# Scratch-tile slot assignment in the row-preparation prologue of a fused pre-LayerNorm GNN layer that uses a Winograd-style block product

A Trainium2 kernel in Tile, reviewed for correctness before it was run.

## The reference

~~~python
import numpy as np
import jax
import jax.numpy as jnp
def _softmax(x, axis=-1):
    return jax.nn.softmax(x, axis=axis)
def _gelu(x):
    return jax.nn.gelu(x, approximate=True)
def _silu(x):
    return jax.nn.silu(x)
def _sigmoid(x):
    return jax.nn.sigmoid(x)
def _layernorm(x, axis=-1, eps=1e-5):
    m = jnp.mean(x, axis=axis, keepdims=True)
    v = jnp.var(x, axis=axis, keepdims=True)
    return (x - m) / jnp.sqrt(v + eps)
def _scatter_add(tgt, idx, src, axis=0):
    return tgt.at[idx].add(src)
def _segment_sum(src, seg, n):
    return jax.ops.segment_sum(src, seg, n)
kernel_name = 'mk_adj_preln_d1_adj_768_5037e4'
def setup_inputs(seed: int = 0):
    np.random.seed(seed)
    _w = jnp.asarray
    def _rec_inputs():
        import jax
        import jax.numpy as jnp
        _gk = jax.random.key(seed)
        x = -0.001003 + 1 * jax.random.normal(jax.random.fold_in(_gk, 1), (64, 256, 768), jnp.float32)
        _a = jax.random.bernoulli(jax.random.fold_in(_gk, 2), 0.015625, (64, 256, 256))
        adj = _a.astype(jnp.int32)
        return x, adj
    x, adj = _rec_inputs()
    def _L0_gnn_setup():
        import jax, jax.numpy as jnp
        import numpy as np
        B, L, H = (8, 256, 768)
        R = 128
        NUM_REL = 80
        NUM_BASE = NUM_REL // 2
        key = jax.random.key(seed)
        ks = jax.random.split(key, 12)
        s = 0.02
        E = jax.random.normal(ks[3], (NUM_REL, R), jnp.float32) * s
        E = E.at[0].set(0.0)
        return {'hidden_states': jax.random.normal(ks[0], (B, L, H), jnp.float32), 'heads': jax.random.randint(ks[1], (B, L, L), 0, 2), 'rels': jax.random.randint(ks[2], (B, L, L), 0, NUM_BASE), 'E': E, 'Wadj': jax.random.normal(ks[4], (H, H), jnp.float32) * s, 'badj': jnp.zeros((H,), jnp.float32), 'Wrev': jax.random.normal(ks[5], (H, H), jnp.float32) * s, 'brev': jnp.zeros((H,), jnp.float32), 'Wself': jax.random.normal(ks[6], (H, H), jnp.float32) * s, 'bself': jnp.zeros((H,), jnp.float32), 'Wr': jax.random.normal(ks[7], (H, R), jnp.float32) * s, 'br': jnp.zeros((H,), jnp.float32), 'Wrr': jax.random.normal(ks[8], (H, R), jnp.float32) * s, 'brr': jnp.zeros((H,), jnp.float32)}
    _L0_gnn_all = _L0_gnn_setup()
    _L0_gnn_in = {k: v for k, v in _L0_gnn_all.items() if k in ('E', 'Wadj', 'badj', 'Wrev', 'brev', 'Wself', 'bself', 'Wr', 'br', 'Wrr', 'brr', )}
    del _L0_gnn_all
    return {
        "x": x,
        "adj": adj,
        "L0_gnn_E": _L0_gnn_in["E"],
        "L0_gnn_Wadj": _L0_gnn_in["Wadj"],
        "L0_gnn_badj": _L0_gnn_in["badj"],
        "L0_gnn_Wrev": _L0_gnn_in["Wrev"],
        "L0_gnn_brev": _L0_gnn_in["brev"],
        "L0_gnn_Wself": _L0_gnn_in["Wself"],
        "L0_gnn_bself": _L0_gnn_in["bself"],
        "L0_gnn_Wr": _L0_gnn_in["Wr"],
        "L0_gnn_br": _L0_gnn_in["br"],
        "L0_gnn_Wrr": _L0_gnn_in["Wrr"],
        "L0_gnn_brr": _L0_gnn_in["brr"],
    }
def reference(x, adj, L0_gnn_E, L0_gnn_Wadj, L0_gnn_badj, L0_gnn_Wrev, L0_gnn_brev, L0_gnn_Wself, L0_gnn_bself, L0_gnn_Wr, L0_gnn_br, L0_gnn_Wrr, L0_gnn_brr):
    import jax
    import jax.numpy as jnp
    def _L0_gnn_ref(hidden_states, heads, rels, E, Wadj, badj, Wrev, brev, Wself, bself, Wr, br, Wrr, brr):
        import jax, jax.numpy as jnp
        import numpy as np
        B, L, H = (8, 256, 768)
        R = 128
        NUM_REL = 80
        NUM_BASE = NUM_REL // 2
        hs = hidden_states
        adj = heads.astype(hs.dtype)
        radj = jnp.swapaxes(adj, 1, 2)
        deg = adj.sum(-1)
        rdeg = radj.sum(-1)
        deg_c = jnp.where(deg > 0, deg, 1.0)
        rdeg_c = jnp.where(rdeg > 0, rdeg, 1.0)
        ctx = jnp.matmul(adj, hs @ Wadj.T + badj) / deg_c[..., None]
        ctx = ctx + jnp.matmul(radj, hs @ Wrev.T + brev) / rdeg_c[..., None]
        ctx = ctx + hs @ Wself.T + bself
        agg = jnp.einsum('bij,bijr->bir', adj, E[rels])
        rel = agg @ Wr.T + br * deg[..., None]
        rr = jnp.swapaxes(rels, 1, 2) + NUM_BASE
        rr = jnp.where(rr > NUM_BASE, rr, 0)
        ragg = jnp.einsum('bij,bijr->bir', radj, E[rr])
        rel = rel + ragg @ Wrr.T + brr * rdeg[..., None]
        return ctx + rel
    h = jnp.maximum(_layernorm(x, axis=-1), 0.0)
    x = x + _L0_gnn_ref(h, adj, adj, L0_gnn_E, L0_gnn_Wadj, L0_gnn_badj, L0_gnn_Wrev, L0_gnn_brev, L0_gnn_Wself, L0_gnn_bself, L0_gnn_Wr, L0_gnn_br, L0_gnn_Wrr, L0_gnn_brr)
    return x
~~~

## The kernel before

This version deadlocked:

~~~text
DeadlockException: Deadlock detected!
Tile pick_130 (needed by I-131, InstMemset from kernel.py::92) is waiting for a slot of tag 'xT' of pool 'pool1' (bufs=1); all of that tag's slots are held by xT_0_108.
If the tiles on a line above must be live at the same time, raise bufs= for their tag or give some of them another tag.
  line 449, in kernel: with _tile.TileContext(nc) as tc:
~~~

~~~python
from contextlib import ExitStack
import concourse.bass as bass
import concourse.tile as tile
from concourse import mybir
from concourse.bass import ts
from concourse.masks import make_identity
from concourse._compat import with_exitstack
F32 = mybir.dt.float32
F32R = mybir.dt.float32r
BF16 = mybir.dt.bfloat16
I32 = mybir.dt.int32
AF = mybir.ActivationFunctionType
ALU = mybir.AluOpType
AX = mybir.AxisListType
P = 128
EPS = 1e-5
MEAN, RSTD, RDEG, RRDEG = 8, 9, 10, 11
@with_exitstack
def kernel_body(
    ctx: ExitStack,
    tc: tile.TileContext,
    x: bass.AP,
    x_t: bass.AP,
    adj: bass.AP,
    e_t: bass.AP,
    wadj_t: bass.AP,
    wrev_t: bass.AP,
    wself_t: bass.AP,
    wr_t: bass.AP,
    wrr_t: bass.AP,
    bias: bass.AP,
    out: bass.AP,
):
    nc = tc.nc
    B, L, H = x.shape
    NREL = e_t.shape[1]
    NBASE = NREL // 2
    C = L // P
    F = H // P
    FH = F // 2
    HO = H // 2
    NROW = 5
    x_v = x.rearrange("b (c p) d -> b p c d", p=P)
    xt_v = x_t.rearrange("b (f p) i -> b p f i", p=P)
    adj_v = adj.rearrange("b (c p) s j -> b p c s j", p=P)
    out_v = out.rearrange("b (c p) d -> b p c d", p=P)
    const = ctx.enter_context(tc.tile_pool(name="const", bufs=1))
    ident = const.tile([P, P], F32, name="ident")
    make_identity(nc, ident)
    ones = const.tile([P, 1], F32, name="ones")
    nc.vector.memset(ones, 1.0)
    half = const.tile([P, C], F32, name="half")
    nc.vector.memset(half, -0.5)
    others = const.tile([P, B], F32, name="others")
    flag = const.tile([1, 1], I32, name="flag")
    def main_path(main: ExitStack):
        pool1 = main.enter_context(tc.tile_pool(name="pool1", bufs=1))
        pool2 = main.enter_context(tc.tile_pool(name="pool2", bufs=2))
        pool3 = main.enter_context(tc.tile_pool(name="pool3", bufs=3))
        dram = main.enter_context(tc.tile_pool(name="dram", bufs=3, space=bass.MemoryType.DRAM))
        ps2 = main.enter_context(tc.tile_pool(name="ps2", bufs=2, space=bass.MemoryType.PSUM))
        ps1 = main.enter_context(tc.tile_pool(name="ps1", bufs=1, space=bass.MemoryType.PSUM))
        w11, w21, w22, t1, t2, t3, t4 = (
            pool1.tile([P, FH, 3, HO], F32, name=n) for n in ("w11", "w21", "w22", "t1", "t2", "t3", "t4")
        )
        rows = pool1.tile([P, 4, HO], F32R, name="rows")
        tok = [pool1.tile([P, C, NROW], F32, name=f"tok{i}") for i in range(2)]
        cols = [pool1.tile([P, C, 64], F32, name=f"cols{i}") for i in range(2)]
        def load_weights():
            def block(t, k, n):
                for s, w in enumerate((wadj_t, wrev_t, wself_t)):
                    v = w.rearrange("(f p) o -> p f o", p=P)
                    nc.sync.dma_start(t[:, :, s, :], v[:, k * FH : (k + 1) * FH, ts(n, HO)])
            block(w11, 0, 0)
            block(w21, 1, 0)
            block(t3, 0, 1)
            block(w22, 1, 1)
        def combine_weights():
            nc.vector.tensor_sub(t1, t3, w11)
            nc.vector.tensor_sub(t2, w22, t1)
            nc.vector.tensor_sub(t4, w21, t2)
            nc.vector.tensor_sub(t3, w22, t3)
        def prepare_rows():
            eT = pool1.tile([P, NREL], F32, name="eT")
            nc.sync.dma_start(eT, e_t)
            wr = [pool1.tile([P, H], F32, tag=f"hl{k}", name=f"wr{k}") for k in range(2)]
            nc.sync.dma_start(wr[0], wr_t)
            nc.sync.dma_start(wr[1], wrr_t)
            brow = pool3.tile([P, H], F32, tag="x", name="brow")
            nc.vector.memset(brow, 0.0)
            pick = pool1.tile([P, 2, P], F32, tag="xT", name="pick")
            nc.vector.memset(pick, 0.0)
            for q in range(4):
                nc.sync.dma_start(brow[q * 32 : q * 32 + NROW, :], bias)
                nc.vector.tensor_copy(pick[:, 0, q * 32 + 3 : q * 32 + 4], eT[:, 1:2])
                nc.vector.tensor_copy(pick[:, 1, q * 32 + 4 : q * 32 + 5], eT[:, NBASE + 1 : NBASE + 2])
            hi = pool1.tile([P, H], F32R, tag="hx", name="rows_hi")
            for n in range(2):
                pr = ps2.tile([P, 512], F32, tag="pa", name=f"pr{n}")
                for k in range(2):
                    nc.tensor.matmul(pr[:, :HO], pick[:, k, :], wr[k][:, ts(n, HO)], start=(k == 0), stop=(k == 1))
                nc.vector.tensor_add(brow[:, ts(n, HO)], brow[:, ts(n, HO)], pr[:, :HO])
            nc.vector.tensor_copy(hi, brow)
            hi = hi.bitcast(F32)
            nc.vector.tensor_sub(brow, brow, hi)
            nc.vector.tensor_copy(rows, brow[:, :1].unsqueeze(2).to_broadcast([P, 4, HO]))
            for q in range(4):
                at = slice(q * 32, (q + 1) * 32)
                src = (hi if q % 2 == 0 else brow)[at, :]
                zero = pick[at, 0, 16:17].to_broadcast([32, HO])
                c = q // 2
                for k, part in enumerate(((0, 0, 1), (1, 0, 1), (1, 1, 1), None)):
                    if part is None:
                        nc.vector.tensor_scalar(
                            rows[at, k, :], src[:, ts(1, HO)], 1.0 if c == 0 else -1.0, None, op0=ALU.mult
                        )
                    elif part[0] == c:
                        nc.vector.tensor_copy(rows[at, k, :], src[:, ts(part[1], HO)])
                    else:
                        nc.vector.tensor_copy(rows[at, k, :], zero)
        S = [{} for _ in range(B)]
        def load(b):
            s = S[b]
            s["x"] = pool3.tile([P, C, H], F32, tag="x", name=f"x_{b}")
            nc.sync.dma_start(s["x"], x_v[b])
            s["adj"] = pool1.tile([P, C, 2, L], I32, tag="adj", name=f"adj_{b}")
            nc.sync.dma_start(s["adj"], adj_v[b])
            s["xT"] = pool1.tile([P, F, L], F32, tag="xT", name=f"xT_{b}")
            nc.sync.dma_start(s["xT"], xt_v[b])
        def degrees(b):
            s = S[b]
            s["a"] = pool2.tile([P, C, 2, L], F32R, tag="a", name=f"a_{b}")
            for c in range(C):
                for k in range(2):
                    nc.scalar.activation(
                        s["a"][:, c, k, :], s["adj"][:, c, k, :], AF.Copy, accum_out=tok[b % 2][:, c, 4 - k : 5 - k]
                    )
        def statistics(b):
            s = S[b]
            t, v = tok[b % 2], cols[b % 2]
            stats = pool2.tile([P, C, 2, 6], F32, tag="stats", name=f"stats_{b}")
            for c in range(C):
                for n in range(2):
                    nc.vector.bn_stats(stats[:, c, n, :], s["x"][:, c, ts(n, HO)])
                nc.vector.bn_aggr(v[:, c, MEAN : RSTD + 1], stats[:, c, :, :])
            nc.vector.tensor_scalar(v[:, :, RSTD], v[:, :, RSTD], EPS, None, op0=ALU.add)
            nc.gpsimd.tensor_tensor(v[:, :, RSTD], v[:, :, RSTD], half, op=ALU.pow)
            junk = pool1.tile([P, C, L], BF16, tag="junk", name=f"junk_{b}")
            a = s["adj"][:, :, 1, :]
            nc.vector.scalar_tensor_tensor(
                junk, a, 1.0, a, op0=ALU.is_equal, op1=ALU.not_equal, accum_out=others[:, b : b + 1]
            )
            nc.vector.tensor_scalar(t[:, :, 0:2], t[:, :, 3:5], 0.0, None, op0=ALU.is_gt)
            nc.vector.tensor_scalar(v[:, :, RDEG : RRDEG + 1], t[:, :, 3:5], 1.0, None, op0=ALU.max)
            nc.vector.reciprocal(v[:, :, RDEG : RRDEG + 1], v[:, :, RDEG : RRDEG + 1])
            to = v.rearrange("p c (k r) -> p c k r", k=2)[:, :, :, :NROW]
            nc.vector.tensor_copy(to, t.unsqueeze(2).to_broadcast([P, C, 2, NROW]))
        def spread(b):
            s = S[b]
            v = cols[b % 2]
            pt = ps1.tile([P, P], F32, tag="pt", name=f"pt_{b}")
            nc.tensor.transpose(pt, v.rearrange("p c k -> p (c k)"), ident)
            s["tokT"] = pool2.tile([P, P], F32R, tag="tokT", name=f"tokT_{b}")
            nc.scalar.activation(s["tokT"], pt, AF.Copy)
            line = pool2.tile([P, P], F32, tag="line", name=f"line_{b}")
            nc.scalar.activation(line, pt, AF.Copy)
            d = dram.tile([4, C, P], F32, tag="d", name=f"d_{b}")
            for c in range(C):
                nc.sync.dma_start(d[:, c, :], line[c * 64 + MEAN : c * 64 + RRDEG + 1, :])
            s["row"] = pool1.tile([P, 4, L], F32, tag="row", name=f"row_{b}")
            nc.sync.dma_start(
                s["row"].rearrange("p k i -> p (k i)"), d.rearrange("k c p -> (k c p)").partition_broadcast(P)
            )
        def normalise(b):
            s = S[b]
            v = cols[b % 2]
            s["hi"] = pool1.tile([P, C, H], F32R, tag="hl0", name=f"hi_{b}")
            s["lo"] = pool1.tile([P, C, H], F32R, tag="hl1", name=f"lo_{b}")
            hx = pool1.tile([P, C, H], F32, tag="hx", name=f"hx_{b}")
            for c in range(C):
                rstd = v[:, c, RSTD : RSTD + 1]
                nc.vector.tensor_scalar(
                    hx[:, c, :], s["x"][:, c, :], v[:, c, MEAN : MEAN + 1], 0.0, op0=ALU.subtract, op1=ALU.max
                )
                nc.scalar.activation(s["hi"][:, c, :], hx[:, c, :], AF.Copy, scale=rstd)
                nc.vector.scalar_tensor_tensor(
                    s["lo"][:, c, :], hx[:, c, :], rstd, s["hi"][:, c, :].bitcast(F32), op0=ALU.mult, op1=ALU.subtract
                )
        def new_left(b):
            S[b]["X"] = pool2.tile([P, F, 3, L], F32, tag="X", name=f"X_{b}")
        def self_features(b):
            s = S[b]
            xT, row = s["xT"], s["row"]
            for k, op in ((0, ALU.subtract), (1, ALU.mult)):
                nc.gpsimd.tensor_tensor(xT, xT, row[:, k : k + 1, :].to_broadcast([P, F, L]), op=op)
            nc.scalar.activation(s["X"][:, :, 2, :], xT, AF.Relu)
        def aggregate(b, f):
            s = S[b]
            pa = ps2.tile([P, 512], F32, tag="pa", name=f"pa_{b}_{f}")
            k = 0
            for c in range(C):
                for part in ("hi", "lo"):
                    nc.tensor.matmul(
                        pa, s[part][:, c, ts(f, P)], s["a"][:, c, :, :].rearrange("p s i -> p (s i)"),
                        start=(k == 0), stop=(k == 2 * C - 1),
                    )
                    k += 1
            nc.vector.tensor_mul(
                s["X"][:, f, 0:2, :].rearrange("p s i -> p (s i)"), pa, s["row"][:, 2:4, :].rearrange("p s i -> p (s i)")
            )
        def left(b):
            X = S[b]["X"]
            def block(c, k):
                return X[:, k * FH : (k + 1) * FH, :, ts(c, P)]
            return block(0, 0), block(0, 1), block(1, 0), block(1, 1)
        def combine_left(b):
            s = S[b]
            a11, a12, a21, a22 = left(b)
            s["s1"] = pool1.tile([P, FH, 3, P], F32, tag="s1", name=f"s1_{b}")
            nc.gpsimd.tensor_tensor(s["s1"], a21, a22, op=ALU.add)
            nc.gpsimd.tensor_tensor(a21, a11, a21, op=ALU.subtract)
            nc.gpsimd.tensor_tensor(a11, s["s1"], a11, op=ALU.subtract)
            nc.gpsimd.tensor_tensor(a12, a12, a11, op=ALU.subtract)
        def product(b, ps, l, w, start, stop=True, row=None):
            n = 0
            for f in range(FH):
                for k in range(3):
                    nc.tensor.matmul(
                        ps, l[:, f, k, :], w[:, f, k, :], start=(start and n == 0),
                        stop=(stop and row is None and n == 3 * FH - 1), skip_group_check=not start,
                    )
                    n += 1
            if row is not None:
                nc.tensor.matmul(
                    ps, S[b]["tokT"], rows[:, row, :], start=False, stop=stop, skip_group_check=not start
                )
        def bank(b, name, pool=None):
            return (pool or ps1).tile([P, 512], F32, tag=name, name=f"{name}_{b}")[:, :HO]
        def add_out(b, c, n, ps):
            o = S[b]["x"][:, c, ts(n, HO)]
            nc.vector.tensor_add(o, ps, o)
        def step(t):
            M, A, N = t, t + 1, t + 2
            has_m, has_a, has_n = 0 <= M < B, 0 <= A < B, 0 <= N < B
            if has_n:
                load(N)
            if t == -2:
                load_weights()
                prepare_rows()
                combine_weights()
            if has_a:
                new_left(A)
            if has_m:
                a11, a12, a21, a22 = left(M)
                p1 = bank(M, "p1", ps2)
                product(M, p1, a11, w11, True)
            if has_a:
                aggregate(A, 0)
                aggregate(A, 1)
            if has_m:
                add_out(M, 0, 0, p1)
                combine_left(M)
                p2 = bank(M, "p2")
                product(M, p2, a12, w21, True, row=0)
            if has_a:
                aggregate(A, 2)
                aggregate(A, 3)
                self_features(A)
            if has_n:
                degrees(N)
                statistics(N)
            if has_m:
                add_out(M, 0, 0, p2)
                p4 = bank(M, "p4")
                product(M, p4, a22, t4, True, row=1)
            if has_a:
                aggregate(A, 4)
                aggregate(A, 5)
            if has_m:
                add_out(M, 1, 0, p4)
                p5 = bank(M, "p5")
                product(M, p5, S[M]["s1"], t1, True, row=2)
            if has_n:
                spread(N)
            if has_m:
                add_out(M, 1, 1, p5)
                product(M, p1, a11, t2, False)
                add_out(M, 0, 1, p1)
            if has_n:
                normalise(N)
            if has_m:
                product(M, p5, a12, w22, False, row=3)
                add_out(M, 0, 1, p5)
                product(M, p1, a21, t3, False)
                o = S[M]["x"][:, 1, :].rearrange("p (n o) -> p n o", n=2)
                nc.vector.tensor_add(o, p1.unsqueeze(1).to_broadcast([P, 2, HO]), o)
                nc.sync.dma_start(out_v[M], S[M]["x"])
        for i in range(2):
            nc.vector.memset(tok[i], 1.0)
            nc.vector.memset(cols[i], 0.0)
        for t in range(-2, B):
            step(t)
        total = pool1.tile([P, 1], F32, name="total")
        nc.vector.tensor_reduce(total, others, AX.X, ALU.add)
        pf = ps1.tile([P, P], F32, tag="pt", name="pf")
        nc.tensor.matmul(pf[:1, :1], total, ones[:, :1], start=True, stop=True)
        nc.vector.tensor_copy(flag, pf[:1, :1])
    def general_path(sub: ExitStack):
        pool1 = sub.enter_context(tc.tile_pool(name="g1", bufs=1))
        psum = sub.enter_context(tc.tile_pool(name="gp", bufs=2, space=bass.MemoryType.PSUM))
        w_sb = [pool1.tile([P, F, H], F32, name=f"g_w{i}") for i in range(3)]
        for t, src in zip(w_sb, (wadj_t, wrev_t, wself_t)):
            nc.sync.dma_start(t, src.rearrange("(f p) o -> p f o", p=P))
        brow = pool1.tile([NROW, H], F32, name="g_brow")
        nc.sync.dma_start(brow, bias)
        eT = pool1.tile([P, NREL], F32, name="g_eT")
        nc.sync.dma_start(eT, e_t)
        wide = pool1.tile([P, P], F32, name="g_ones")
        nc.vector.memset(wide, 1.0)
        ew = pool1.tile([NREL, 2, H], F32, name="g_ew")
        for s, src in enumerate((wr_t, wrr_t)):
            w = pool1.tile([P, H], F32, name=f"g_wr{s}")
            nc.sync.dma_start(w, src)
            for n in range(2):
                pe = psum.tile([P, 512], F32, tag="po", name=f"g_pe{s}{n}")
                nc.tensor.matmul(pe[:NREL, :HO], eT, w[:, ts(n, HO)], start=True, stop=True)
                nc.vector.tensor_copy(ew[:, s, ts(n, HO)], pe[:NREL, :HO])
        with tc.For_i(0, B, 1) as b:
            x_sb = pool1.tile([P, C, H], F32, name="g_x")
            nc.sync.dma_start(x_sb, x_v[b])
            adj_sb = pool1.tile([P, C, 2, L], I32, name="g_adj")
            nc.sync.dma_start(adj_sb, adj_v[b])
            val = pool1.tile([P, C, 2, L], F32, name="g_val")
            nc.vector.tensor_copy(val, adj_sb)
            stats = pool1.tile([P, C, 2, 6], F32, name="g_stats")
            mv = pool1.tile([P, C, 2], F32, name="g_mv")
            h = pool1.tile([P, C, H], F32, name="g_h")
            for c in range(C):
                for n in range(2):
                    nc.vector.bn_stats(stats[:, c, n, :], x_sb[:, c, ts(n, HO)])
                nc.vector.bn_aggr(mv[:, c, :], stats[:, c, :, :])
            nc.vector.tensor_scalar(mv[:, :, 1], mv[:, :, 1], EPS, None, op0=ALU.add)
            nc.gpsimd.tensor_tensor(mv[:, :, 1], mv[:, :, 1], half, op=ALU.pow)
            for c in range(C):
                nc.vector.tensor_scalar(
                    h[:, c, :], x_sb[:, c, :], mv[:, c, 0:1], 0.0, op0=ALU.subtract, op1=ALU.max
                )
                nc.vector.tensor_scalar(h[:, c, :], h[:, c, :], mv[:, c, 1:2], None, op0=ALU.mult)
            tok = pool1.tile([P, C, NROW], F32, name="g_tok")
            nc.vector.memset(tok, 1.0)
            for k in range(2):
                nc.vector.tensor_reduce(tok[:, :, 4 - k], val[:, :, k, :], AX.X, ALU.add)
            nc.vector.tensor_scalar(tok[:, :, 0:2], tok[:, :, 3:5], 0.0, None, op0=ALU.is_gt)
            nc.vector.scalar_tensor_tensor(
                tok[:, :, 0:2], tok[:, :, 3:5], 0.0, tok[:, :, 0:2], op0=ALU.min, op1=ALU.add
            )
            tokT = pool1.tile([NROW, L], F32, name="g_tokT")
            for c in range(C):
                pt = psum.tile([P, 512], F32, tag="pt", name=f"g_pt{c}")
                nc.tensor.transpose(pt[:NROW, :P], tok[:, c, :], ident)
                nc.vector.tensor_copy(tokT[:, ts(c, P)], pt[:NROW, :P])
            pd = psum.tile([P, 512], F32, tag="pt", name="g_pd")
            for c in range(C):
                nc.tensor.matmul(
                    pd, wide, val[:, c].rearrange("p s i -> p (s i)"), start=(c == 0), stop=(c == C - 1)
                )
            rdeg = pool1.tile([P, 2 * L], F32, name="g_rdeg")
            nc.vector.tensor_scalar(rdeg, pd, 0.0, None, op0=ALU.is_le)
            nc.vector.scalar_tensor_tensor(rdeg, pd, 0.0, rdeg, op0=ALU.max, op1=ALU.add)
            nc.vector.reciprocal(rdeg, rdeg)
            left = pool1.tile([P, F, 3, L], F32, name="g_left")
            for f in range(F):
                pa = psum.tile([P, 512], F32, tag="pt", name=f"g_pa{f}")
                for c in range(C):
                    nc.tensor.matmul(
                        pa, h[:, c, ts(f, P)], val[:, c].rearrange("p s i -> p (s i)"),
                        start=(c == 0), stop=(c == C - 1),
                    )
                nc.vector.tensor_mul(left[:, f, 0:2, :].rearrange("p s i -> p (s i)"), pa, rdeg)
                ph = psum.tile([P, 512], F32, tag="po", name=f"g_ph{f}")
                for c in range(C):
                    nc.tensor.transpose(ph[:, ts(c, P)], h[:, c, ts(f, P)], ident)
                nc.vector.tensor_copy(left[:, f, 2, :], ph[:, :L])
            junk = pool1.tile([P, L], F32, name="g_junk")
            idx = pool1.tile([P, C, 2, L], F32, name="g_idx")
            for c in range(C):
                fwd, ifwd = val[:, c, 1, :], idx[:, c, 1, :]
                rev, irev = val[:, c, 0, :], idx[:, c, 0, :]
                nc.vector.tensor_scalar(ifwd, fwd, 0.0, float(NREL), op0=ALU.is_lt, op1=ALU.mult)
                nc.vector.tensor_add(ifwd, ifwd, fwd)
                nc.vector.tensor_scalar(ifwd, ifwd, 0.0, float(NREL - 1), op0=ALU.max, op1=ALU.min)
                nc.vector.tensor_scalar(irev, rev, float(NBASE), float(NREL - 1), op0=ALU.add, op1=ALU.min)
                nc.vector.scalar_tensor_tensor(irev, rev, 0.0, irev, op0=ALU.is_gt, op1=ALU.mult)
            sums = pool1.tile([P, NREL], F32, name="g_sums")
            sumsT = pool1.tile([NREL, 2, L], F32, name="g_sumsT")
            for s in range(2):
                for c in range(C):
                    for k in range(NREL):
                        nc.vector.scalar_tensor_tensor(
                            junk, idx[:, c, 1 - s, :], float(k), val[:, c, 1 - s, :], op0=ALU.is_equal, op1=ALU.mult,
                            accum_out=sums[:, k : k + 1],
                        )
                    ps = psum.tile([P, 512], F32, tag="pt", name=f"g_ps{s}{c}")
                    nc.tensor.transpose(ps[:NREL, :P], sums, ident)
                    nc.vector.tensor_copy(sumsT[:, s, ts(c, P)], ps[:NREL, :P])
            for c in range(C):
                for n in range(2):
                    terms = [(tokT[:, ts(c, P)], brow)]
                    terms += [(sumsT[:, s, ts(c, P)], ew[:, s, :]) for s in range(2)]
                    terms += [(left[:, f, s, ts(c, P)], w_sb[s][:, f, :]) for f in range(F) for s in range(3)]
                    po = psum.tile([P, 512], F32, tag="po", name=f"g_po{c}{n}")
                    for k, (lhsT, w) in enumerate(terms):
                        nc.tensor.matmul(
                            po[:, :HO], lhsT, w[:, ts(n, HO)], start=(k == 0), stop=(k == len(terms) - 1)
                        )
                    o = x_sb[:, c, ts(n, HO)]
                    nc.vector.tensor_add(o, po[:, :HO], o)
            nc.sync.dma_start(out_v[b], x_sb)
    with ExitStack() as main:
        with tc.manual_schedule():
            main_path(main)
    any_other = nc.values_load(flag[0:1, 0:1])
    with tc.If(any_other > 0), ExitStack() as sub:
        general_path(sub)
_PRE = "L0_gnn_"
_TRANSPOSED = ("E", "Wadj", "Wrev", "Wself", "Wr", "Wrr")
_ROWS = ("badj", "brev", "bself", "br", "brr")
def kernel(**inputs):
    import numpy as _np
    import concourse.bacc as _bacc
    import concourse.tile as _tile
    from concourse import mybir as _mybir
    from concourse.bass_utils import run_bass_kernel_spmd as _run
    x, adj = _np.asarray(inputs["x"]), _np.asarray(inputs["adj"])
    given = {
        "x": x,
        "x_t": x.transpose(0, 2, 1),
        "adj": _np.stack([adj.transpose(0, 2, 1), adj], axis=2),
        **{n: _np.asarray(inputs[_PRE + n]).T for n in _TRANSPOSED},
        "bias": _np.stack([_np.asarray(inputs[_PRE + n]) for n in _ROWS]),
    }
    nc = _bacc.Bacc("TRN2", target_bir_lowering=False, num_devices=1)
    arrays, args = {}, []
    for name, a in given.items():
        a = _np.ascontiguousarray(a)
        arrays[f"in_{name}_dram"] = a
        args.append(nc.dram_tensor(f"in_{name}_dram", a.shape, _mybir.dt.from_np(a.dtype), kind="ExternalInput").ap())
    args.append(nc.dram_tensor("out_0_dram", x.shape, _mybir.dt.float32, kind="ExternalOutput").ap())
    with _tile.TileContext(nc) as tc:
        kernel_body(tc, *args)
    r = _run(nc, [arrays], core_ids=[0])
    return r.results[0]["out_0_dram"]
~~~

## The change

The kernel computes x plus a graph layer over relu(layernorm(x)). It works in a three-stage software pipeline over 64 batches, with the adjacency, reverse and self products stacked into one 2304-deep contraction. That contraction is evaluated as a seven-product Winograd scheme over 2x2 blocks, and bias and relation terms enter through a small token-row matmul. This revision gives the prologue's `pick` scratch tile the slot of `s1`, which stays idle until the first product stage, so that the prologue no longer waits for the transposed input that was already loaded.

~~~diff
--- before.py
+++ after.py
@@ -87,9 +87,9 @@
             nc.sync.dma_start(wr[0], wr_t)
             nc.sync.dma_start(wr[1], wrr_t)
             brow = pool3.tile([P, H], F32, tag="x", name="brow")
             nc.vector.memset(brow, 0.0)
-            pick = pool1.tile([P, 2, P], F32, tag="xT", name="pick")
+            pick = pool1.tile([P, 2, P], F32, tag="s1", name="pick")
             nc.vector.memset(pick, 0.0)
             for q in range(4):
                 nc.sync.dma_start(brow[q * 32 : q * 32 + NROW, :], bias)
                 nc.vector.tensor_copy(pick[:, 0, q * 32 + 3 : q * 32 + 4], eT[:, 1:2])
~~~

## The check

The check is the build for the chip, then a run in the instruction-level simulator with its race detector on. The run must end, and the outputs must be finite and agree with the reference within bounds. The ways it can end:

A. it passes
B. a data race: two accesses to the same memory (SBUF, PSUM or DRAM) that nothing orders, a PSUM bank conflict among them
C. a semaphore race: a wait that different increments can meet, or an increment or clear that is not ordered with a wait and can change what the wait sees
D. deadlock or hang: instructions wait on each other for ever, whether the build finds the cycle, the simulator stops, or the run times out
E. NaN or inf turns up in an output or on the way
F. wrong values: finite, but they differ from the reference by more than the check allows
G. a read of memory that was never written or still holds another tile's data, or an access out of bounds
H. the build refuses the kernel: no space, an operand or instruction that the hardware rules do not allow, or a check of the builder such as low-precision accumulation
I. the chip stops the program with an error

## The review, before the run

**Slots after the change.** `pick` is 1024 B per partition and `s1` is 4608 B, so the slot does not grow. The first `s1_0` write is in `combine_left(0)` at t=0. The last `pick` reads are the `zero` copies in `prepare_rows` at t=-2. The reported cycle is gone.

The other borrowed slots also drain in time:
- `wr0` and `wr1` (hl0, hl1) end before `normalise(0)`.
- `rows_hi` (hx) ends before `hx_0`.
- `brow` takes one of three `x` slots and is finished before `x_2`.

**Remaining slot waits.** Two tags have more live tiles in written order than slots.
- `xT` (bufs=1): `load(N)` comes before `self_features(A)`, so the sync queue waits there. `self_features(A)` needs `row_A` and `xT_A`, both loaded a step earlier, and nothing that stands behind `load(N)` in the sync queue, so there is no cycle.
- `tokT` (bufs=2): `spread(N)` precedes `product(M, p5, a12, w22, False, row=3)`, the last reader of `tokT_M`. ScalarE waits for that PE product. The product waits only for `add_out(M, 1, 1, p5)`, which precedes `normalise(N)` on VectorE, so there is no cycle either.

Both hold if `manual_schedule` keeps order per engine. A strict global order would deadlock at `xT_1`.

**Space.** SBUF comes to about 205 KiB per partition against roughly 208 usable. PSUM uses pa×2, p1×2, pt, p2, p4 and p5, which is exactly 8 banks.

**Uninitialised reads.** `cols`, `tok`, `pick` and `brow` are fully memset. All 18 planes of `X` are written by six `aggregate` calls and `self_features`. Column 16 of `pick` stays zero, so `zero` is valid.

**PSUM accumulation.** Each of p1, p2, p4 and p5 opens with a start matmul over 384 columns. Later products use start=False on the same columns, so they add, as the Trainium skill's PSUM page describes. Reads between products are ordered by the tracked tile accesses.

**Bias rows.** The tok order (deg>0, rdeg>0, 1, deg, rdeg) matches `_ROWS`. `rows[3]` holds c0n1 minus c1n1, which correctly replaces the c1n1 bias already in p5. The hi/lo split by odd and even q is sound.

**Flag.** Every adj value is 0 or 1, so `others` sums to zero and the general path does not run to overwrite the result.

**Block algebra, which deserves the least trust.** `combine_left` rewrites its operands in place on GpSimd:
- s1 = A21+A22
- a21 = A11−A21
- a11 = s1−A11 = S2
- a12 = A12−S2 = S4, by `nc.gpsimd.tensor_tensor(a12, a12, a11, op=ALU.subtract)`

Products against that state:
- p1 = A11·B11 is issued before `combine_left`. Correct.
- p4 = A22·(B21−T2) wants A22, which `combine_left` does not rewrite; p5 = S1·T1, p1 += S2·T2, p5 += S4·B22 and p1 += S3·T3 all want the combined operands. Correct, and C12, C21 and C22 come out right.
- p2 must be A12·B21 with the original A12. The code calls `combine_left(M)` first and then `product(M, p2, a12, w21, True, row=0)`. `a12` is a view of the same bytes of `X`, so tracked dependencies make the PE wait for the subtraction and read S4.

Output block (0,0) receives only p1 and p2. It therefore becomes A11·B11 + (A12−S2)·B21, which is off by −(A21+A22−A11)·B21. Nothing later compensates.

Size of the error: the self plane contributes about 384 × 1.18 × 0.0004 ≈ 0.18 of variance. The two aggregated planes, at a degree near 4, add about 0.14 together. The RMS error is about 0.55 on outputs of order 1, across rows 0–127 and columns 0–383 of every batch. It is finite, ordered and far above rounding. The earlier deadlock would have hidden it, because nothing ran.

**Other hazards.** Tile accesses, including the DRAM bounce through `d`, are tracked, so no data or semaphore race is visible. The earlier version was traced to the end of the context, which makes a refusal of an operand less likely.

A 5%, B 2%, C 1%, D 13%, E 1%, F 73%, G 2%, H 2%, I 1%.

Forecast: F.

## The result

The version gave wrong values.

~~~text
output 0 (64, 256, 768): relative error 2.507e-01 (under 2e-2 is asked for); farthest at (15, 50, 94): 5.359750747680664 for 2.2693052291870117
~~~

## The repair

A later version passed the same check. Against the failing version:

~~~diff
--- before.py
+++ after.py
@@ -259,9 +259,9 @@
                 aggregate(A, 1)
             if has_m:
                 add_out(M, 0, 0, p1)
-                combine_left(M)
                 p2 = bank(M, "p2")
                 product(M, p2, a12, w21, True, row=0)
+                combine_left(M)
             if has_a:
                 aggregate(A, 2)
                 aggregate(A, 3)
~~~

## Why

**The fault.** In `step`, the failing version ran these three lines in this order:

`combine_left(M)`
`p2 = bank(M, "p2")`
`product(M, p2, a12, w21, True, row=0)`

The Winograd scheme needs p2 = A12·B21, with A12 as `aggregate` and `self_features` left it. `a12` is not a copy. It is the view `X[:, k * FH : (k + 1) * FH, :, ts(c, P)]` of the tile `X`. The last line of `combine_left` is `nc.gpsimd.tensor_tensor(a12, a12, a11, op=ALU.subtract)`, which overwrites those bytes. By then `a11` already holds S2 = A21 + A22 − A11, so `a12` becomes A12 − S2. The product follows in program order and reads the new bytes, so p2 = (A12 − S2)·B21.

**Where it lands.** `add_out(M, 0, 0, p1)` and `add_out(M, 0, 0, p2)` are the only additions to block (0, 0), so the extra −S2·B21 stays there. That block is rows 0–127 and columns 0–383, for every M from 0 to 63. The farthest point, (15, 50, 94), lies inside it. The other three blocks never use p2. They take A11·B11, which is issued before `combine_left`, and A22, which it leaves alone; otherwise they want the combined operands and get them.

**The size.** For relu of a unit normal, the mean square is 0.5, the squared mean 0.159 and the variance 0.341.

- Self plane: S2 has mean square 3 × 0.341 + 0.159 = 1.18, and 384 × 1.18 × 0.0004 ≈ 0.18.
- Aggregated planes: at mean degree 4, the mean of 1/degree is about 0.32. S2 then has mean square about 0.49, which gives about 0.075 per plane.
- The total is about 0.33, an RMS error near 0.57 over a quarter of the output.
- The output variance is about 1 + 0.15 + 2 × 0.08, an RMS near 1.15.

The ratio is 0.5 × 0.57 / 1.15 ≈ 0.25, against the printed 2.507e-01. This takes the relative error to be a ratio of norms over the whole output, which the message does not state.

**The repair.** It moves one line: `combine_left(M)` now follows `product(M, p2, a12, w21, True, row=0)`. The product reads the original A12, and the subtraction into the same bytes is traced after it, so it must wait for that read. `product(M, p1, a11, w11, True)` was already ahead of `combine_left`. Every product that needs a combined left operand, namely both halves of p5 and the two later additions to p1, is still issued after it. p4 reads `a22`, which `combine_left` does not rewrite. This cures the arithmetic and does not merely silence the check: nothing else changed and the check passed.

**What has nothing to do with it.** The edit under review, `pick` moved from tag `xT` to tag `s1`, removed the reported slot deadlock and left the product order alone. The wrong order stood in the earlier version too, but that version stopped at the build and produced no values to compare. The slots, PSUM banks, bias rows and the general path are unchanged between the failing and the passing version.

**Not settled.** The message gives one point and one aggregate. That the other three blocks were right in the failing run follows from the algebra and from the later pass, not from a printed value.

## On a chip

A chip would compute the same wrong block, because the fault is the program's own order of a correctly sequenced overwrite and read, and involves no race or checker rule. This rests on the code; no run on a chip is shown.

## The review in hindsight

The review named the cause and chose the right letter. The deciding step was to write down what each of `a11`, `a12`, `a21` and `a22` holds after `combine_left`, and then ask of every product whether it wants the original or the combined operand. That left p2 as the single mismatch: "The code calls `combine_left(M)` first and then `product(M, p2, a12, w21, True, row=0)`."

It also saw that dependency tracking would not help. Tracking makes the product wait for the subtraction, so the result is orderly and wrong and no race is reported.

Its size estimate of 0.55 RMS agrees with the printed relative error once it is spread over a quarter of the output. The predicted rows and columns contain the printed farthest point.

The review left open whether `manual_schedule` keeps order per engine or globally, which fits its 13% on a deadlock. The run ended with values to compare, so no deadlock arose.

## What to carry to other kernels

When a block scheme rewrites its operands in place, list what each buffer holds after every rewrite, and mark for each product whether it wants the old or the new contents. Automatic dependency tracking enforces the order that was written, so a read that needs the old contents but is placed after the overwrite raises no race and can yield finite wrong values. A version that stopped with a deadlock has had none of its arithmetic checked, so review the whole data path again when a small edit first lets it run.
